# A change to a kernel

A Trainium2 kernel in raw Bass. Each change is traced through the code before it is run; then its result is given, and at the end why.

## The inputs

From the reference program:

~~~python
kernel_name = 'mk_xattn_seq_d1_seqx_r2_659d9c'
~~~

The reference program's inputs, by name, type and shape:

~~~text
x: float32 [4, 2048, 640]
ctx_2048: float32 [4, 128, 1024]
fside_Bx4x4_0: float32 [4, 4, 4]
L0_xattn_w_q: float32 [640, 640]
L0_xattn_w_k: float32 [1024, 640]
L0_xattn_w_v: float32 [1024, 640]
L0_xattn_w_k_ip: float32 [1024, 640]
L0_xattn_w_v_ip: float32 [1024, 640]
L0_xattn_w_out: float32 [640, 640]
L0_xattn_b_out: float32 [640]
~~~

## The kernel

This version passes the check below. Parts that the changes do not touch are left out, as marked.

~~~python
from contextlib import ExitStack
import numpy as np
import concourse.bass as bass
from concourse import mybir
F32 = mybir.dt.float32
F32R = mybir.dt.float32r
ALU = mybir.AluOpType
ACT = mybir.ActivationFunctionType
AX_X = mybir.AxisListType.X
P = 128
B, S, D, C = 4, 2048, 640, 1024
HEADS, DH = 20, 32
KEYS, TEXT, IP = 128, 120, 8
BOXES = 4
W = 512
J = P // DH
G = HEADS // J
RT = W // P
TILES = B * S // W
TPB = S // W
CK = C // P
NEG = -10000.0
SCALE = float(DH) ** -0.5
STACK = 3 * DH + 1
IPROWS = 3 * J * IP
TURNED = IPROWS + J
GRID_W, GRID_H = 64, 32
assert GRID_W * GRID_H == S
def wait(engine, sem, value):
    if isinstance(value, int) and value <= 0:
        return
    engine.wait_ge(sem, value)
def snap(engine, value):
    return value if isinstance(value, int) else engine.snap(value)
def xattn_kernel(nc, xT, ctxT, boxes, gx, gy, ident, wq, wk, wv, wkip, wvip, wo, bo, outT):
    def scratch(name, shape, dt):
        return nc.dram_tensor(name, shape, dt, kind="Internal").ap()
# ... lines 38 to 40 left out
    vip_hi_d = scratch("vip_hi_d", (B, IP, D), F32)
    vip_lo_d = scratch("vip_lo_d", (B, IP, D), F32)
    with ExitStack() as ctx:
        def sb(name, shape, dt=F32, where=None):
            return (where or ctx).enter_context(nc.sbuf_tensor(name, shape, dt))
        def sem(name):
            return ctx.enter_context(nc.semaphore(name))
        wq_hi = sb("wq_hi", [P, G, D], F32R)
        wq_lo = sb("wq_lo", [P, G, D], F32R)
        wo_hi = sb("wo_hi", [P, G, D], F32R)
        wo_lo = sb("wo_lo", [P, G, D], F32R)
        bias = sb("bias", [P, G])
        idn = sb("idn", [P, P])
        mask = sb("mask", [P, TILES * RT, IP])
        x_sb = sb("x_sb", [P, 2 * G * W])
        x_loaded = [sem(f"x_loaded{k}") for k in range(G)]
# ... lines 57 to 59 left out
        attention(nc, ctx, sb, sem, xT, x_sb, x_loaded, outT, wq_hi, wq_lo, wo_hi, wo_lo, bias, idn, mask,
                  kt_hi_d, kt_lo_d, v_d, vip_hi_d, vip_lo_d)
def keys_and_values(nc, ctx, sb, sem, xT, x_sb, x_loaded, ctxT, boxes, gx, gy, ident, wq, wk, wv, wkip, wvip, wo, bo,
                    wq_hi, wq_lo, wo_hi, wo_lo, bias, idn, mask,
                    kt_hi_d, kt_lo_d, v_d, vip_hi_d, vip_lo_d):
    HALF = D // 2
    BANKS = 8
    ALL_TEXT = B * TEXT
    with ExitStack() as temp:
        ctx_sb = sb("ctx_sb", [P, CK, B * KEYS], F32, temp)
        w_a = sb("w_a", [P, CK, D], F32, temp)
        w_b = sb("w_b", [P, CK, D], F32, temp)
        w_c = sb("w_c", [P, CK, D], F32, temp)
        w_raw = sb("w_raw", [P, G, D], F32, temp)
        kt_hi = sb("kt_hi", [P, G, B * KEYS], F32R, temp)
        kt_lo = sb("kt_lo", [P, G, B * KEYS], F32R, temp)
        v_sb = sb("v_sb", [TEXT, B, D], F32, temp)
        vip_hi = sb("vip_hi", [B * IP, D], F32R, temp)
        vip_lo = sb("vip_lo", [B * IP, D], F32R, temp)
        box = sb("box", [P, B, BOXES * 4], F32, temp)
        grid_x = sb("grid_x", [P, 1], F32, temp)
        grid_y = sb("grid_y", [P, B * BOXES, S // P], F32, temp)
        inside = sb("inside", [P, B, S // P, BOXES], F32, temp)
        test_x = sb("test_x", [P, B, BOXES, 2], F32, temp)
        test_y = sb("test_y", [P, 2, S // P], F32, temp)
        anybox = sb("anybox", [P, B, S // P], F32, temp)
        bank = [temp.enter_context(nc.psum_tensor(f"kv_bank{i}", [P, W], F32)) for i in range(BANKS)]
        raw_loaded = [sem("wq_loaded"), sem("wo_loaded")]
        small_loaded = sem("small_loaded")
        chunk_loaded = [sem(f"chunk_loaded{k}") for k in range(CK)]
        w_loaded = {n: sem(f"{n}_loaded") for n in ("wkip", "wv", "wvip")}
        text_used = sem("text_used")
        group_mm = sem("kv_group_mm")
        group_read = sem("kv_group_read")
        group_lo = sem("kv_group_lo")
        raw_hi = sem("raw_hi")
        raw_lo = sem("raw_lo")
        mask_step = sem("mask_step")
        stored = sem("kv_stored")
        K_BANKS, V_BANKS, IP_BANKS = G, 2 * B, 2
        FILLS = K_BANKS + V_BANKS + IP_BANKS
        with nc.Block() as block:
            @block.sync
            def _(sp):
                for k in range(CK):
                    rows = slice(k * P, (k + 1) * P)
                    sp.dma_start(ctx_sb[:, k, :], ctxT[rows, :]).then_inc(chunk_loaded[k], 16)
                    sp.dma_start(w_a[:, k, :], wk[rows, :]).then_inc(chunk_loaded[k], 16)
                sp.dma_start(w_b[:, :, :], wkip.rearrange("(k p) n -> p k n", p=P)).then_inc(w_loaded["wkip"], 16)
                sp.dma_start(w_c[:, :, :], wv.rearrange("(k p) n -> p k n", p=P)).then_inc(w_loaded["wv"], 16)
                sp.dma_start(w_raw[:, :, :], wq.rearrange("(k p) n -> p k n", p=P)).then_inc(raw_loaded[0], 16)
                sp.dma_start(idn[:, :], ident).then_inc(small_loaded, 16)
                sp.dma_start(bias[:, :], bo.rearrange("(p g) -> p g", g=G)).then_inc(small_loaded, 16)
                sp.dma_start(grid_x[:, :], gx).then_inc(small_loaded, 16)
                sp.dma_start(grid_y[:, :, :], gy).then_inc(small_loaded, 16)
                sp.dma_start(box[:, :, :].rearrange("p b n -> p (b n)"),
                             boxes.to_broadcast([P, B * BOXES * 4])).then_inc(small_loaded, 16)
                sp.wait_ge(text_used, 1)
                sp.dma_start(w_a[:, :, :], wvip.rearrange("(k p) n -> p k n", p=P)).then_inc(w_loaded["wvip"], 16)
                sp.wait_ge(raw_hi, 1)
                sp.wait_ge(raw_lo, 1)
                sp.dma_start(w_raw[:, :, :], wo.rearrange("(k p) n -> p k n", p=P)).then_inc(raw_loaded[1], 16)
                for k in range(G):
                    sp.dma_start(x_sb[:, k * W:(k + 1) * W], xT[k * P:(k + 1) * P, 0:W]).then_inc(x_loaded[k], 16)
                sp.wait_ge(group_read, K_BANKS)
                sp.dma_start(kt_hi_d, kt_hi[:, :, :].bitcast(F32)).then_inc(stored, 16)
                sp.wait_ge(group_lo, K_BANKS)
                sp.dma_start(kt_lo_d, kt_lo[:, :, :].bitcast(F32)).then_inc(stored, 16)
                sp.wait_ge(group_read, K_BANKS + V_BANKS)
                sp.dma_start(v_d.rearrange("b p n -> p b n"), v_sb[:, :, :]).then_inc(stored, 16)
                sp.wait_ge(group_read, FILLS)
                sp.dma_start(vip_hi_d.rearrange("b k n -> (b k) n"), vip_hi[:, :].bitcast(F32)).then_inc(stored, 16)
                sp.wait_ge(group_lo, K_BANKS + IP_BANKS)
                sp.dma_start(vip_lo_d.rearrange("b k n -> (b k) n"), vip_lo[:, :].bitcast(F32)).then_inc(stored, 16)
                sp.wait_ge(stored, 5 * 16)
            @block.tensor
            def _(pe):
                for k in range(CK):
                    pe.wait_ge(chunk_loaded[k], 2 * 16)
                    for g in range(G):
                        last = nc.tensor.matmul(bank[g][:, 0:ALL_TEXT], w_a[:, k, g * P:(g + 1) * P],
                                                ctx_sb[:, k, 0:ALL_TEXT], start=k == 0, stop=k == CK - 1)
                last.then_inc(text_used, 1)
                pe.wait_ge(w_loaded["wkip"], 16)
                for g in range(G):
                    for k in range(CK):
                        last = nc.tensor.matmul(bank[g][:, ALL_TEXT:], w_b[:, k, g * P:(g + 1) * P],
                                                ctx_sb[:, k, ALL_TEXT:], start=k == 0, stop=k == CK - 1)
                    last.then_inc(group_mm, 1)
                pe.wait_ge(w_loaded["wv"], 16)
                for n in range(K_BANKS, FILLS):
                    if n >= BANKS:
                        pe.wait_ge(group_read, n - BANKS + 1)
                        pe.wait_ge(group_lo, min(n - BANKS + 1, K_BANKS))
                    half = (n - K_BANKS) % 2
                    if n < K_BANKS + V_BANKS:
                        b = (n - K_BANKS) // 2
                        for k in range(CK):
                            last = nc.tensor.matmul(bank[n % BANKS][0:TEXT, 0:HALF], ctx_sb[:, k, b * TEXT:(b + 1) * TEXT],
                                                    w_c[:, k, half * HALF:(half + 1) * HALF],
                                                    start=k == 0, stop=k == CK - 1)
                    else:
                        pe.wait_ge(w_loaded["wvip"], 16)
                        for k in range(CK):
                            last = nc.tensor.matmul(bank[n % BANKS][0:B * IP, 0:HALF], ctx_sb[:, k, ALL_TEXT:],
                                                    w_a[:, k, half * HALF:(half + 1) * HALF],
                                                    start=k == 0, stop=k == CK - 1)
                    last.then_inc(group_mm, 1)
            @block.scalar
            def _(act):
                def split_raw(i, hi):
                    act.wait_ge(raw_loaded[i], 16)
                    nc.scalar.activation(hi[:, :, :], w_raw[:, :, :], ACT.Copy).then_inc(raw_hi, 1)
                for g in range(G):
                    act.wait_ge(group_mm, g + 1)
                    nc.scalar.activation(kt_hi[:, g, :], bank[g][:, :], ACT.Copy).then_inc(group_read, 1)
                split_raw(0, wq_hi)
                for n in range(K_BANKS, FILLS):
                    act.wait_ge(group_mm, n + 1)
                    half = (n - K_BANKS) % 2
                    part = slice(half * HALF, (half + 1) * HALF)
                    if n < K_BANKS + V_BANKS:
                        nc.scalar.activation(v_sb[:, (n - K_BANKS) // 2, part], bank[n % BANKS][0:TEXT, 0:HALF],
                                             ACT.Copy).then_inc(group_read, 1)
                    else:
                        nc.scalar.activation(vip_hi[:, part], bank[n % BANKS][0:B * IP, 0:HALF],
                                             ACT.Copy).then_inc(group_read, 1)
                    if n == K_BANKS + 1:
                        split_raw(1, wo_hi)
            @block.vector
            def _(dve):
                steps = 0
                def step(instruction):
                    nonlocal steps
                    steps += 1
                    instruction.then_inc(mask_step, 1)
                    dve.wait_ge(mask_step, steps)
                dve.wait_ge(small_loaded, 5 * 16)
                bv = box[:, :, :].rearrange("p b (m c) -> p b m c", m=BOXES)
                nc.vector.tensor_scalar(test_x[:, :, :, 0], bv[:, :, :, 0], grid_x[:, 0:1], None, ALU.is_le)
                step(nc.vector.tensor_scalar(test_x[:, :, :, 1], bv[:, :, :, 2], grid_x[:, 0:1], None, ALU.is_ge))
                step(nc.vector.tensor_tensor(test_x[:, :, :, 0], test_x[:, :, :, 0], test_x[:, :, :, 1], ALU.mult))
                for b in range(B):
                    for m in range(BOXES):
                        nc.vector.tensor_scalar(test_y[:, 0, :], grid_y[:, 0, :], bv[:, b, m, 1:2],
                                                test_x[:, b, m, 0:1], ALU.is_ge, ALU.mult)
                        step(nc.vector.tensor_scalar(test_y[:, 1, :], grid_y[:, 0, :], bv[:, b, m, 3:4],
                                                     None, ALU.is_le))
                        step(nc.vector.tensor_tensor(inside[:, b, :, m], test_y[:, 0, :], test_y[:, 1, :],
                                                     ALU.mult))
                step(nc.vector.tensor_reduce(anybox[:, :, :], inside[:, :, :, :], AX_X, ALU.max))
                rows = mask[:, :, :].rearrange("p (b r) k -> p b r k", b=B)
                for m in range(BOXES):
                    nc.vector.tensor_scalar(rows[:, :, :, m], anybox[:, :, :], NEG, None, ALU.mult)
                step(nc.vector.tensor_scalar(rows[:, :, :, BOXES:IP], inside[:, :, :, :], -NEG, NEG,
                                             ALU.mult, ALU.add))
                for g in range(G):
                    dve.wait_ge(group_read, g + 1)
                    nc.vector.tensor_tensor(kt_lo[:, g, :], bank[g][:, :], kt_hi[:, g, :].bitcast(F32),
                                            ALU.subtract).then_inc(group_lo, 1)
                for i, (hi, lo) in enumerate(((wq_hi, wq_lo), (wo_hi, wo_lo))):
                    dve.wait_ge(raw_loaded[i], 16)
                    dve.wait_ge(raw_hi, i + 1)
                    nc.vector.tensor_tensor(lo[:, :, :], w_raw[:, :, :], hi[:, :, :].bitcast(F32),
                                            ALU.subtract).then_inc(raw_lo, 1)
                for half in range(2):
                    n = K_BANKS + V_BANKS + half
                    dve.wait_ge(group_read, n + 1)
                    part = slice(half * HALF, (half + 1) * HALF)
                    nc.vector.tensor_tensor(vip_lo[:, part], bank[n % BANKS][0:B * IP, 0:HALF],
                                            vip_hi[:, part].bitcast(F32), ALU.subtract).then_inc(group_lo, 1)
def attention(nc, ctx, sb, sem, xT, x_sb, x_loaded, outT, wq_hi, wq_lo, wo_hi, wo_lo, bias, idn, mask,
              kt_hi_d, kt_lo_d, v_d, vip_hi_d, vip_lo_d):
    out_sb = sb("out_sb", [P, 2, W])
    x_hi = sb("x_hi", [P, G, W], F32R)
    x_lo = sb("x_lo", [P, G, W], F32R)
    q_hi = sb("q_hi", [P, 2, W], F32R)
# ... lines 237 to 257 left out
    v_sb = sb("v_now", [TEXT, D])
    vst = sb("vst", [IPROWS, G, P], F32R)
    def psum(name):
        return ctx.enter_context(nc.psum_tensor(name, [P, W], F32))
    q_bank = psum("q_bank")
    a_bank = [psum(f"a_bank{i}") for i in range(2)]
    s_bank = ctx.enter_context(nc.psum_tensor("s_bank", [P, 2, W], F32))
# ... lines 265 to 275 left out
    ipv_mm, turned, out_mm, x_used = sem("ipv_mm"), sem("turned"), sem("out_mm"), sem("x_used")
    q_hi_done, exp_done, rows_copied = sem("q_hi_done"), sem("exp_done"), sem("rows_copied")
    ln_done, rough_done = sem("ln_done"), sem("rough_done")
    ip_exp_done, att_hi_done, x_hi_done = sem("ip_exp_done"), sem("att_hi_done"), sem("x_hi_done")
# ... lines 280 to 285 left out
    ip_p_done, att_lo_done, x_lo_done = sem("ip_p_done"), sem("att_lo_done"), sem("x_lo_done")
    UNITS = TILES * G
    CLEARED = 7
    KB_DMAS, KST_DMAS, V_DMAS, VST_DMAS = 3 * J, 3, 1, 3 * J
    def earlier(t, g, lag):
        return (t, g - lag) if g >= lag else (t - 1, g - lag + G)
    def no_more(count):
        return min(count, UNITS) if isinstance(count, int) else count
    def stores_before(t, m):
        return t * len(range(m % 2, G, 2)) + m // 2
    def x_slot(t, k):
        return (t % 2) * (G * W) + k * W
    def runs(t, g):
        return not isinstance(t, int) or 0 <= t < TILES
    def has_next(t):
        return not isinstance(t, int) or t < TILES - 1
    def batches(t):
        return t // TPB + 1
    def over_tiles(engine, iteration):
        iteration(0)
        with engine.Fori(1, TILES) as t:
            iteration(t)
        iteration(TILES)
    with nc.Block() as block:
        @block.sync
        def _(sp):
            def load_x(t, k):
                column = snap(sp, t * W)
                slot = snap(sp, x_slot(t, k))
                wait(sp, out_done, G * (t - 2) + k + 1)
                sp.dma_start(x_sb[:, bass.ds(slot, W)],
                             xT[k * P:(k + 1) * P, bass.ds(column, W)]).then_inc(x_loaded[k], 16)
            def store(t, m):
                column = snap(sp, t * W)
                sp.wait_ge(out_done, G * t + m + 1)
                sp.dma_start(outT[m * P:(m + 1) * P, bass.ds(column, W)],
                             out_sb[:, m % 2, :]).then_inc(out_stored[m % 2], 16)
            def load_kb(b):
                wait(sp, bound_mm, RT * G * TPB * b)
                for j in range(J):
                    rows = slice(j, P, J)
                    sp.dma_start(kb[rows, :, j * TEXT:(j + 1) * TEXT].bitcast(F32),
                                 kt_hi_d[rows, :, bass.ds(b * TEXT, TEXT)]).then_inc(kb_loaded, 16)
                    at = J * TEXT + j * IP
                    sp.dma_start(kb[rows, :, at:at + IP].bitcast(F32),
                                 kt_hi_d[rows, :, bass.ds(B * TEXT + b * IP, IP)]).then_inc(kb_loaded, 16)
                    sp.dma_start(kb_lo[rows, :, j * IP:(j + 1) * IP].bitcast(F32),
                                 kt_lo_d[rows, :, bass.ds(B * TEXT + b * IP, IP)]).then_inc(kb_loaded, 16)
            def load_kst(b):
                wait(sp, score_mm, 2 * G * TPB * b)
                for i, src in enumerate((kt_hi_d, kt_hi_d, kt_lo_d)):
                    sp.dma_start(kst[i * DH:(i + 1) * DH, :, :, :].bitcast(F32).rearrange("r j g n -> r (j g) n"),
                                 src[:, :, bass.ds(b * TEXT, TEXT)]).then_inc(kst_loaded, 16)
            def load_v(b):
                wait(sp, pv_mm, G * TPB * b)
                sp.dma_start(v_sb[:, :], v_d[b, :, :]).then_inc(v_loaded, 16)
            def load_vst(b):
                wait(sp, ipv_mm, G * TPB * b)
# ... lines 344 to 349 left out
            def iteration(t, batch=None):
                front = runs(t, 0)
                for g in range(G):
                    if g == 0 and batch is not None:
                        load_kb(batch)
                    if g == 2 and batch is not None:
                        load_kst(batch)
                    if g == 3 and batch is not None:
                        load_v(batch)
                    if front:
                        for i, (src, made) in enumerate(((q_hi, q_hi_done), (q_lo, q_lo_done), (q_hi, q_hi_done))):
                            if i < 2:
                                sp.wait_ge(made, G * t + g + 1)
                            sp.dma_start(stack[i * DH:(i + 1) * DH, g, :, :].bitcast(F32), src[:, g % 2, :].bitcast(F32)
                                         ).then_inc(q_stacked[g], 16)
                    if g == 3 and batch is not None:
                        load_vst(batch)
                    if g == 3:
                        for m in range(G):
                            if runs(t - 1, 0):
                                store(t - 1, m)
                            if front and has_next(t):
                                load_x(t + 1, m)
                    ta, ga = earlier(t, g, 1)
                    if runs(ta, ga):
                        sp.wait_ge(rows_copied, G * t + g)
                        sp.dma_start(stack[3 * DH:STACK, ga, :, :].bitcast(F32),
                                     by_row[IPROWS:TURNED, :].bitcast(F32)).then_inc(m_stacked[ga], 16)
# ... lines 378 to 391 left out
        def _(pe):
# ... lines 393 to 449 left out
            def ip_values(t, g):
                pe.wait_ge(sums_read, G * t + g + 1)
                pe.wait_ge(rows_copied, G * t + g + 3)
                if g == 0:
                    pe.wait_ge(vst_loaded, 16 * VST_DMAS * batches(t))
                nc.tensor.matmul(l_bank[:, :], vst[:, g, :], by_row[0:IPROWS, :], start=True, stop=True
                                 ).then_inc(ipv_mm, 1)
            def turn(t, g):
# ... lines 458 to 467 left out
                for rt in range(RT):
                    last = nc.tensor.transpose(t_bank[0:TURNED, rt * P:(rt + 1) * P], by_query[:, rt, :],
                                               idn[:, :])
                last.then_inc(turned, 1)
            def output(t):
                for m in range(G):
# ... lines 474 to 481 left out
                    for k in range(G):
# ... lines 483 to 487 left out
                        last = nc.tensor.matmul(bank[:, :], wo_hi[:, k, cols], att_hi[:, k, :],
                                                start=False, stop=k == G - 1)
                    last.then_inc(out_mm, 1)
            def iteration(t):
                for g in range(G):
                    now, a, s, c = (t, g), earlier(t, g, 1), earlier(t, g, 3), earlier(t, g, 4)
                    if runs(*s):
                        score(*s, 0)
                    if runs(*now):
                        project(*now, 0)
                        project(*now, 1)
                    if runs(*a):
                        bound(*a, 0)
                        bound(*a, 1)
                    if runs(*now):
                        project(*now, 2)
                    if runs(*s):
                        score(*s, 1)
                    if runs(*now):
                        project(*now, 3)
                    if runs(*c):
                        ip_values(*c)
                    if runs(*a):
                        bound(*a, 2)
                    if runs(*now):
                        project(*now, 4)
                    if runs(*a):
                        bound(*a, 3)
                    if g == 3 and runs(t - 1, 0):
                        output(t - 1)
                    if runs(*s):
                        values(*s)
                    if runs(*a) or runs(*s):
                        turn(t, g)
            over_tiles(pe, iteration)
        @block.scalar
        def _(act):
            def exps(t, g, pair):
                u = G * t + g
                act.wait_ge(score_mm, 2 * u + pair + 1)
                wait(act, pv_mm, u)
                nc.scalar.activation(probs[:, 2 * pair:2 * pair + 2, :], s_bank[0:TEXT, :, :], ACT.Exp,
                                     scale=SCALE).then_inc(exp_done, 1)
            def copy_rows(t, g):
                u = G * t + g
                act.wait_ge(turned, u)
                wait(act, ipv_mm, u - 3)
                tp, gp = earlier(t, g, 2)
                if runs(tp, gp):
                    act.wait_ge(m_stacked[gp], 16 * (tp + 1))
                nc.scalar.activation(by_row[:, :], t_bank[0:TURNED, :], ACT.Copy).then_inc(rows_copied, 1)
            def att_high(t, g):
                act.wait_ge(att_done, G * t + g + 1)
                wait(act, out_mm, G * t)
                nc.scalar.activation(att_hi[:, g, :], att[:, :], ACT.Copy).then_inc(att_hi_done, 1)
            def q_high(t, g):
                u = G * t + g
                act.wait_ge(q_mm, u + 1)
                lag = 1 if g == 0 else 2
                wait(act, bound_mm, RT * (u - lag + 1))
                tp, gp = earlier(t, g, lag)
                if runs(tp, gp):
                    act.wait_ge(q_stacked[gp], 3 * 16 * (tp + 1))
                nc.scalar.activation(q_hi[:, g % 2, :], q_bank[:, :], ACT.Copy).then_inc(q_hi_done, 1)
            def rough_reciprocal(t, g):
                u = G * t + g
                act.wait_ge(pv_mm, u + 1)
                wait(act, refined, u)
                nc.scalar.activation(rough[:, :], l_bank[:, :], ACT.Ln).then_inc(ln_done, 1)
                act.wait_ge(ln_done, u + 1)
                nc.scalar.activation(rough[:, :], rough[:, :], ACT.Exp, scale=-1.0).then_inc(rough_done, 1)
            def ip_exps(t, g):
                u = G * t + g
                act.wait_ge(ip_sub_done, u + 1)
                wait(act, ip_norm_done, u)
                nc.scalar.activation(ip_e[:, :, :], ip_x[:, :, :], ACT.Exp).then_inc(ip_exp_done, 1)
            def x_high(t, k):
                slot = snap(act, x_slot(t, k))
                act.wait_ge(x_loaded[k], 16 * (t + 1))
                if k < G - 1:
                    wait(act, x_used, (G - 1) * (t - 1) + k + 1)
                else:
                    wait(act, q_mm, G * t)
                nc.scalar.activation(x_hi[:, k, :], x_sb[:, bass.ds(slot, W)], ACT.Copy).then_inc(x_hi_done, 1)
            def iteration(t):
                for g in range(G):
                    now, a, s, c = (t, g), earlier(t, g, 1), earlier(t, g, 3), earlier(t, g, 4)
                    split = g == G - 1 and has_next(t)
                    if runs(*s):
                        exps(*s, 0)
                    if split:
                        x_high(t + 1, 0)
                    if runs(*s):
                        exps(*s, 1)
                    if split:
                        x_high(t + 1, 1)
                    if runs(*c):
                        att_high(*c)
                    if split:
                        x_high(t + 1, 2)
                        x_high(t + 1, 3)
                    if runs(*now):
                        q_high(*now)
                    if split:
                        x_high(t + 1, 4)
                    if runs(*s):
                        rough_reciprocal(*s)
                    if runs(*a) or runs(*s):
                        copy_rows(t, g)
                    if runs(*a):
                        ip_exps(*a)
            nc.scalar.preload_act_table_set("natural_log_exp_and_others")
            for k in range(G):
                x_high(0, k)
            iteration(0)
            with act.Fori(1, TILES - 1) as t:
                iteration(t)
            iteration(TILES - 1)
            iteration(TILES)
        @block.vector
        def _(dve):
            def read_bound(t, g, rt):
                u = G * t + g
                bank = a_bank[rt % 2]
                dve.wait_ge(bound_mm, RT * u + rt + 1)
                if rt == 0:
                    wait(dve, turned, u)
                    wait(dve, ip_sub_done, u)
                nc.vector.tensor_reduce(by_query[:, rt, IPROWS:TURNED],
                                        bank[:, 0:J * TEXT].rearrange("p (j n) -> p j n", j=J), AX_X, ALU.max,
# ... lines 618 to 623 left out
            def ip_sums(t, g):
                u = G * t + g
                dve.wait_ge(ip_exp_done, u + 1)
                wait(dve, ip_rec_done, u)
                nc.vector.tensor_reduce(ip_sum[:, :], ip_e[:, :, :], AX_X, ALU.add).then_inc(ip_sum_done, 1)
                wait(dve, ip_norm_done, u)
                dve.wait_ge(ip_sum_done, u + 1)
                nc.vector.reciprocal(ip_rec[:, :], ip_sum[:, :]).then_inc(ip_rec_done, 1)
            def scale_values(t, g):
                u = G * t + g
                dve.wait_ge(rough_done, u + 1)
                wait(dve, att_lo_done, u)
                nc.vector.tensor_tensor(att[:, :], l_bank[:, :], rough[:, :], ALU.mult).then_inc(sums_read, 1)
                dve.wait_ge(sums_read, u + 1)
                nc.vector.scalar_tensor_tensor(att[:, :], att[:, :], 2.0, rough[:, :], ALU.subtract, ALU.mult,
                                               reverse0=True).then_inc(refined, 1)
                dve.wait_ge(refined, u + 1)
                nc.vector.tensor_tensor(att[:, :], pv_bank[:, :], att[:, :], ALU.mult).then_inc(scaled_done, 1)
            def add_ip(t, g):
                u = G * t + g
                dve.wait_ge(ipv_mm, u + 1)
                dve.wait_ge(scaled_done, u + 1)
                nc.vector.tensor_tensor(att[:, :], l_bank[:, :], att[:, :], ALU.add).then_inc(att_done, 1)
            def ip_shift(t, g):
                u = G * t + g
                dve.wait_ge(bound_read, RT * (u + 1))
                nc.vector.tensor_reduce(ip_max[:, :], ip_s[:, :, :], AX_X, ALU.max).then_inc(ip_max_done, 1)
                wait(dve, ip_exp_done, u)
                dve.wait_ge(ip_max_done, u + 1)
                nc.vector.tensor_tensor(ip_x[:, :, :], ip_s[:, :, :],
                                        ip_max[:, :].unsqueeze(2).to_broadcast([P, RT * J, IP]),
                                        ALU.subtract).then_inc(ip_sub_done, 1)
            def q_low(t, g):
                u = G * t + g
                dve.wait_ge(q_hi_done, u + 1)
                nc.vector.tensor_tensor(q_lo[:, g % 2, :], q_bank[:, :], q_hi[:, g % 2, :].bitcast(F32),
                                        ALU.subtract).then_inc(q_lo_done, 1)
            def finish(t):
                for m in range(G):
                    residual = x_sb[:, bass.ds(snap(dve, x_slot(t, m)), W)]
                    wait(dve, out_stored[m % 2], 16 * stores_before(t, m))
                    dve.wait_ge(out_mm, G * t + m + 1)
                    bank = q_bank if m % 2 else t_bank
                    nc.vector.scalar_tensor_tensor(out_sb[:, m % 2, :], bank[:, :], bias[:, m:m + 1], residual,
                                                   ALU.add, ALU.add).then_inc(out_done, 1)
            def iteration(t):
                for g in range(G):
                    now, a, i, c = (t, g), earlier(t, g, 1), earlier(t, g, 2), earlier(t, g, 4)
                    if runs(*c):
                        scale_values(*c)
                    if runs(*a):
                        read_bound(*a, 0)
                        read_bound(*a, 1)
                    if runs(*i):
                        ip_sums(*i)
                    if runs(*c):
                        add_ip(*c)
                    if runs(*a):
                        read_bound(*a, 2)
                        read_bound(*a, 3)
                        ip_shift(*a)
                    if runs(*now):
                        q_low(*now)
                    if g == 3 and runs(t - 1, 0):
                        finish(t - 1)
            nc.vector.memset(ones[:, :], 1.0).then_inc(cleared, 1)
            nc.vector.memset(by_query[:, :, :], 0.0).then_inc(cleared, 1)
            nc.vector.memset(kst[3 * DH:STACK, :, :, :].bitcast(F32), 1.0).then_inc(cleared, 1)
            over_tiles(dve, iteration)
        @block.gpsimd
        def _(pool):
            def ip_norm(t, g):
                u = G * t + g
                pool.wait_ge(ip_rec_done, u + 1)
                wait(pool, ip_p_done, u)
                nc.gpsimd.tensor_tensor(ip_n[:, :, :].rearrange("p r (j n) -> p (r j) n", j=J), ip_e[:, :, :],
                                        ip_rec[:, :].unsqueeze(2).to_broadcast([P, RT * J, IP]),
                                        ALU.mult).then_inc(ip_norm_done, 1)
            def ip_split(t, g):
                u = G * t + g
                pool.wait_ge(ip_norm_done, u + 1)
                pool.wait_ge(turned, u + 2)
                hi, lo, again = (by_query[:, :, i * J * IP:(i + 1) * J * IP] for i in range(3))
                unit = one[:, :].unsqueeze(2).to_broadcast([P, RT, J * IP])
                nc.gpsimd.tensor_tensor(hi.bitcast(F32R), ip_n[:, :, :], unit, ALU.mult).then_inc(ip_hi_done, 1)
                nc.gpsimd.tensor_tensor(again.bitcast(F32R), ip_n[:, :, :], unit, ALU.mult).then_inc(ip_hi_done, 1)
                pool.wait_ge(ip_hi_done, 2 * (u + 1))
                nc.gpsimd.tensor_tensor(lo.bitcast(F32R), ip_n[:, :, :], hi, ALU.subtract).then_inc(ip_p_done, 1)
            def att_low(t, g):
                pool.wait_ge(att_hi_done, G * t + g + 1)
                nc.gpsimd.tensor_tensor(att_lo[:, g, :], att[:, :], att_hi[:, g, :].bitcast(F32),
                                        ALU.subtract).then_inc(att_lo_done, 1)
            def x_low(t, k):
                place = x_sb[:, bass.ds(snap(pool, x_slot(t, k)), W)]
                pool.wait_ge(x_hi_done, G * t + k + 1)
                nc.gpsimd.tensor_tensor(x_lo[:, k, :], place, x_hi[:, k, :].bitcast(F32),
                                        ALU.subtract).then_inc(x_lo_done, 1)
            def iteration(t):
                for g in range(G):
                    i, s, c = earlier(t, g, 2), earlier(t, g, 3), earlier(t, g, 4)
                    split = g == G - 1 and has_next(t)
                    if runs(*s):
                        ip_split(*s)
                    if split:
                        x_low(t + 1, 0)
                    if runs(*i):
                        ip_norm(*i)
                    if split:
                        x_low(t + 1, 1)
                    if runs(*c):
                        att_low(*c)
                    if split:
                        for k in range(2, G):
                            x_low(t + 1, k)
            nc.gpsimd.memset(kb[:, :, :].bitcast(F32), 0.0).then_inc(cleared, 1)
            nc.gpsimd.memset(kb_lo[:, :, :].bitcast(F32), 0.0).then_inc(cleared, 1)
            nc.gpsimd.memset(vst[:, :, :].bitcast(F32), 0.0).then_inc(cleared, 1)
            nc.gpsimd.memset(one[:, :], 1.0).then_inc(cleared, 1)
            pool.wait_ge(cleared, CLEARED)
            for k in range(G):
                x_low(0, k)
            iteration(0)
            with pool.Fori(1, TILES - 1) as t:
                iteration(t)
            iteration(TILES - 1)
            iteration(TILES)
def kernel(**inputs):
    import concourse.bacc as bacc
    from concourse.bass_utils import run_bass_kernel_spmd
    def a(name):
        return np.asarray(inputs[name])
    def by_feature(w):
        return np.ascontiguousarray(w.reshape(w.shape[0], G, J, DH).transpose(0, 1, 3, 2).reshape(w.shape[0], D))
# ... lines 757 to 777 left out
    args = [nc.dram_tensor(n, v.shape, mybir.dt.from_np(v.dtype), kind="ExternalInput").ap()
            for n, v in arrays.items()]
    args.append(nc.dram_tensor("outT", (D, B * S), F32, kind="ExternalOutput").ap())
# ... lines 781 to 784 left out
~~~

## The check

Each version is built for the chip and then run in the instruction-level simulator with its race detector on. The run must end, and the outputs must be finite and agree with the reference within bounds. A version can fail by a data race, a semaphore race, a deadlock, NaN or inf, wrong values, a read of memory that it has not written, or a refusal by the build. The simulator fills memory that was never written with NaN and refuses most reads of bytes that still belong to an earlier tile.

## Change 1, to the kernel above

~~~diff
--- before.py
+++ after.py
@@ -63,8 +63,10 @@
                     wq_hi, wq_lo, wo_hi, wo_lo, bias, idn, mask,
                     kt_hi_d, kt_lo_d, v_d, vip_hi_d, vip_lo_d):
     HALF = D // 2
-    BANKS = 8
-    ALL_TEXT = B * TEXT
+    ALL_TEXT, ALL_IP = B * TEXT, B * IP
+    V_FILLS = 2 * B
+    G_LEFT = (G + 1) // 2
+    IP_PARTS = (slice(0, G_LEFT * P), slice(G_LEFT * P, D))
     with ExitStack() as temp:
         ctx_sb = sb("ctx_sb", [P, CK, B * KEYS], F32, temp)
         w_a = sb("w_a", [P, CK, D], F32, temp)
@@ -74,8 +76,9 @@
         kt_hi = sb("kt_hi", [P, G, B * KEYS], F32R, temp)
         kt_lo = sb("kt_lo", [P, G, B * KEYS], F32R, temp)
         v_sb = sb("v_sb", [TEXT, B, D], F32, temp)
-        vip_hi = sb("vip_hi", [B * IP, D], F32R, temp)
-        vip_lo = sb("vip_lo", [B * IP, D], F32R, temp)
+        k_ip = sb("k_ip", [2 * ALL_IP, G_LEFT * P], F32, temp)
+        vip_hi = sb("vip_hi", [P, G_LEFT * P], F32R, temp)
+        vip_lo = sb("vip_lo", [P, G_LEFT * P], F32R, temp)
         box = sb("box", [P, B, BOXES * 4], F32, temp)
         grid_x = sb("grid_x", [P, 1], F32, temp)
         grid_y = sb("grid_y", [P, B * BOXES, S // P], F32, temp)
@@ -83,21 +86,26 @@
         test_x = sb("test_x", [P, B, BOXES, 2], F32, temp)
         test_y = sb("test_y", [P, 2, S // P], F32, temp)
         anybox = sb("anybox", [P, B, S // P], F32, temp)
-        bank = [temp.enter_context(nc.psum_tensor(f"kv_bank{i}", [P, W], F32)) for i in range(BANKS)]
+        k_bank = [temp.enter_context(nc.psum_tensor(f"k_bank{g}", [P, W], F32)) for g in range(G)]
+        spare = [temp.enter_context(nc.psum_tensor(f"kv_bank{i}", [P, W], F32)) for i in range(8 - G)]
+        ip_bank, turn_bank = k_bank[1], k_bank[2]
+        v_bank = [*spare, k_bank[0], k_bank[3], k_bank[4], *spare[0:2]]
+        EARLY_FILLS = len(spare) + 1
         raw_loaded = [sem("wq_loaded"), sem("wo_loaded")]
         small_loaded = sem("small_loaded")
         chunk_loaded = [sem(f"chunk_loaded{k}") for k in range(CK)]
         w_loaded = {n: sem(f"{n}_loaded") for n in ("wkip", "wv", "wvip")}
-        text_used = sem("text_used")
-        group_mm = sem("kv_group_mm")
-        group_read = sem("kv_group_read")
-        group_lo = sem("kv_group_lo")
+        key_mm, key_hi, key_lo = sem("key_mm"), sem("key_hi"), sem("key_lo")
+        value_mm, value_read = sem("value_mm"), sem("value_read")
+        ip_mm, k_ip_copied, k_ip_turned = sem("ip_mm"), sem("k_ip_copied"), sem("k_ip_turned")
+        v_ip_hi, v_ip_lo = sem("v_ip_hi"), sem("v_ip_lo")
         raw_hi = sem("raw_hi")
         raw_lo = sem("raw_lo")
         mask_step = sem("mask_step")
         stored = sem("kv_stored")
-        K_BANKS, V_BANKS, IP_BANKS = G, 2 * B, 2
-        FILLS = K_BANKS + V_BANKS + IP_BANKS
+        def turned_groups(bank):
+            both = bank[:, 0:G_LEFT * 2 * ALL_IP].rearrange("p (g h n) -> p g h n", g=G_LEFT, h=2)
+            return both[:, :, 0, :], both[:, 0:G - G_LEFT, 1, :]
         with nc.Block() as block:
             @block.sync
             def _(sp):
@@ -105,86 +113,112 @@
                     rows = slice(k * P, (k + 1) * P)
                     sp.dma_start(ctx_sb[:, k, :], ctxT[rows, :]).then_inc(chunk_loaded[k], 16)
                     sp.dma_start(w_a[:, k, :], wk[rows, :]).then_inc(chunk_loaded[k], 16)
-                sp.dma_start(w_b[:, :, :], wkip.rearrange("(k p) n -> p k n", p=P)).then_inc(w_loaded["wkip"], 16)
                 sp.dma_start(w_c[:, :, :], wv.rearrange("(k p) n -> p k n", p=P)).then_inc(w_loaded["wv"], 16)
-                sp.dma_start(w_raw[:, :, :], wq.rearrange("(k p) n -> p k n", p=P)).then_inc(raw_loaded[0], 16)
                 sp.dma_start(idn[:, :], ident).then_inc(small_loaded, 16)
                 sp.dma_start(bias[:, :], bo.rearrange("(p g) -> p g", g=G)).then_inc(small_loaded, 16)
                 sp.dma_start(grid_x[:, :], gx).then_inc(small_loaded, 16)
                 sp.dma_start(grid_y[:, :, :], gy).then_inc(small_loaded, 16)
                 sp.dma_start(box[:, :, :].rearrange("p b n -> p (b n)"),
                              boxes.to_broadcast([P, B * BOXES * 4])).then_inc(small_loaded, 16)
-                sp.wait_ge(text_used, 1)
+                sp.dma_start(w_raw[:, :, :], wq.rearrange("(k p) n -> p k n", p=P)).then_inc(raw_loaded[0], 16)
+                sp.dma_start(w_b[:, :, :], wkip.rearrange("(k p) n -> p k n", p=P)).then_inc(w_loaded["wkip"], 16)
+                sp.wait_ge(key_mm, G)
                 sp.dma_start(w_a[:, :, :], wvip.rearrange("(k p) n -> p k n", p=P)).then_inc(w_loaded["wvip"], 16)
+                for k in range(G):
+                    sp.dma_start(x_sb[:, k * W:(k + 1) * W], xT[k * P:(k + 1) * P, 0:W]).then_inc(x_loaded[k], 16)
                 sp.wait_ge(raw_hi, 1)
                 sp.wait_ge(raw_lo, 1)
                 sp.dma_start(w_raw[:, :, :], wo.rearrange("(k p) n -> p k n", p=P)).then_inc(raw_loaded[1], 16)
-                for k in range(G):
-                    sp.dma_start(x_sb[:, k * W:(k + 1) * W], xT[k * P:(k + 1) * P, 0:W]).then_inc(x_loaded[k], 16)
-                sp.wait_ge(group_read, K_BANKS)
+                sp.wait_ge(key_hi, G + 2)
                 sp.dma_start(kt_hi_d, kt_hi[:, :, :].bitcast(F32)).then_inc(stored, 16)
-                sp.wait_ge(group_lo, K_BANKS)
+                sp.wait_ge(key_lo, G + 2)
                 sp.dma_start(kt_lo_d, kt_lo[:, :, :].bitcast(F32)).then_inc(stored, 16)
-                sp.wait_ge(group_read, K_BANKS + V_BANKS)
+                for part, sem_made, dst in ((vip_hi, v_ip_hi, vip_hi_d), (vip_lo, v_ip_lo, vip_lo_d)):
+                    sp.wait_ge(sem_made, 1)
+                    for i, cols in enumerate(IP_PARTS):
+                        rows = slice((2 + i) * ALL_IP, (3 + i) * ALL_IP)
+                        sp.dma_start(dst.rearrange("b k n -> (b k) n")[:, cols],
+                                     part[rows, 0:cols.stop - cols.start].bitcast(F32)).then_inc(stored, 16)
+                sp.wait_ge(value_read, V_FILLS)
                 sp.dma_start(v_d.rearrange("b p n -> p b n"), v_sb[:, :, :]).then_inc(stored, 16)
-                sp.wait_ge(group_read, FILLS)
-                sp.dma_start(vip_hi_d.rearrange("b k n -> (b k) n"), vip_hi[:, :].bitcast(F32)).then_inc(stored, 16)
-                sp.wait_ge(group_lo, K_BANKS + IP_BANKS)
-                sp.dma_start(vip_lo_d.rearrange("b k n -> (b k) n"), vip_lo[:, :].bitcast(F32)).then_inc(stored, 16)
-                sp.wait_ge(stored, 5 * 16)
+                sp.wait_ge(stored, 7 * 16)
             @block.tensor
             def _(pe):
+                def value(n):
+                    b, half = n // 2, n % 2
+                    for k in range(CK):
+                        last = nc.tensor.matmul(v_bank[n][0:TEXT, 0:HALF], ctx_sb[:, k, b * TEXT:(b + 1) * TEXT],
+                                                w_c[:, k, half * HALF:(half + 1) * HALF],
+                                                start=k == 0, stop=k == CK - 1)
+                    last.then_inc(value_mm, 1)
                 for k in range(CK):
                     pe.wait_ge(chunk_loaded[k], 2 * 16)
                     for g in range(G):
-                        last = nc.tensor.matmul(bank[g][:, 0:ALL_TEXT], w_a[:, k, g * P:(g + 1) * P],
-                                                ctx_sb[:, k, 0:ALL_TEXT], start=k == 0, stop=k == CK - 1)
-                last.then_inc(text_used, 1)
+                        mm = nc.tensor.matmul(k_bank[g][:, 0:ALL_TEXT], w_a[:, k, g * P:(g + 1) * P],
+                                              ctx_sb[:, k, 0:ALL_TEXT], start=k == 0, stop=k == CK - 1)
+                        if k == CK - 1:
+                            mm.then_inc(key_mm, 1)
+                pe.wait_ge(w_loaded["wv"], 16)
+                for n in range(EARLY_FILLS):
+                    if n == EARLY_FILLS - 1:
+                        pe.wait_ge(key_hi, G)
+                        pe.wait_ge(key_lo, G)
+                    value(n)
                 pe.wait_ge(w_loaded["wkip"], 16)
-                for g in range(G):
-                    for k in range(CK):
-                        last = nc.tensor.matmul(bank[g][:, ALL_TEXT:], w_b[:, k, g * P:(g + 1) * P],
-                                                ctx_sb[:, k, ALL_TEXT:], start=k == 0, stop=k == CK - 1)
-                    last.then_inc(group_mm, 1)
-                pe.wait_ge(w_loaded["wv"], 16)
-                for n in range(K_BANKS, FILLS):
-                    if n >= BANKS:
-                        pe.wait_ge(group_read, n - BANKS + 1)
-                        pe.wait_ge(group_lo, min(n - BANKS + 1, K_BANKS))
-                    half = (n - K_BANKS) % 2
-                    if n < K_BANKS + V_BANKS:
-                        b = (n - K_BANKS) // 2
-                        for k in range(CK):
-                            last = nc.tensor.matmul(bank[n % BANKS][0:TEXT, 0:HALF], ctx_sb[:, k, b * TEXT:(b + 1) * TEXT],
-                                                    w_c[:, k, half * HALF:(half + 1) * HALF],
-                                                    start=k == 0, stop=k == CK - 1)
-                    else:
-                        pe.wait_ge(w_loaded["wvip"], 16)
-                        for k in range(CK):
-                            last = nc.tensor.matmul(bank[n % BANKS][0:B * IP, 0:HALF], ctx_sb[:, k, ALL_TEXT:],
-                                                    w_a[:, k, half * HALF:(half + 1) * HALF],
-                                                    start=k == 0, stop=k == CK - 1)
-                    last.then_inc(group_mm, 1)
+                pe.wait_ge(w_loaded["wvip"], 16)
+                for k in range(CK):
+                    for i, (w, cols) in enumerate((w, cols) for w in (w_b, w_a) for cols in IP_PARTS):
+                        last = nc.tensor.matmul(ip_bank[i * ALL_IP:(i + 1) * ALL_IP, 0:cols.stop - cols.start],
+                                                ctx_sb[:, k, ALL_TEXT:], w[:, k, cols],
+                                                start=k == 0, stop=k == CK - 1)
+                last.then_inc(ip_mm, 1)
+                value(EARLY_FILLS)
+                pe.wait_ge(small_loaded, 5 * 16)
+                pe.wait_ge(k_ip_copied, 1)
+                for g in range(G_LEFT):
+                    sides = 2 if g < G - G_LEFT else 1
+                    last = nc.tensor.transpose(turn_bank[:, g * 2 * ALL_IP:(g * 2 + sides) * ALL_IP],
+                                               k_ip[0:sides * ALL_IP, g * P:(g + 1) * P],
+                                               idn[0:sides * ALL_IP, 0:sides * ALL_IP])
+                last.then_inc(k_ip_turned, 1)
+                for n in range(EARLY_FILLS + 1, V_FILLS):
+                    if n > EARLY_FILLS + 1:
+                        pe.wait_ge(value_read, n - EARLY_FILLS - 1)
+                    value(n)
             @block.scalar
             def _(act):
                 def split_raw(i, hi):
                     act.wait_ge(raw_loaded[i], 16)
                     nc.scalar.activation(hi[:, :, :], w_raw[:, :, :], ACT.Copy).then_inc(raw_hi, 1)
+                nc.scalar.preload_act_table_set("natural_log_exp_and_others")
                 for g in range(G):
-                    act.wait_ge(group_mm, g + 1)
-                    nc.scalar.activation(kt_hi[:, g, :], bank[g][:, :], ACT.Copy).then_inc(group_read, 1)
+                    act.wait_ge(key_mm, g + 1)
+                    nc.scalar.activation(kt_hi[:, g, 0:ALL_TEXT], k_bank[g][:, 0:ALL_TEXT],
+                                         ACT.Copy).then_inc(key_hi, 1)
                 split_raw(0, wq_hi)
-                for n in range(K_BANKS, FILLS):
-                    act.wait_ge(group_mm, n + 1)
-                    half = (n - K_BANKS) % 2
-                    part = slice(half * HALF, (half + 1) * HALF)
-                    if n < K_BANKS + V_BANKS:
-                        nc.scalar.activation(v_sb[:, (n - K_BANKS) // 2, part], bank[n % BANKS][0:TEXT, 0:HALF],
-                                             ACT.Copy).then_inc(group_read, 1)
-                    else:
-                        nc.scalar.activation(vip_hi[:, part], bank[n % BANKS][0:B * IP, 0:HALF],
-                                             ACT.Copy).then_inc(group_read, 1)
-                    if n == K_BANKS + 1:
+                for n in range(V_FILLS):
+                    if n == EARLY_FILLS:
+                        act.wait_ge(ip_mm, 1)
+                        for i in range(2):
+                            width = IP_PARTS[i].stop - IP_PARTS[i].start
+                            rows = slice(i * ALL_IP, (i + 1) * ALL_IP)
+                            copied = nc.scalar.activation(k_ip[rows, 0:width], ip_bank[rows, 0:width], ACT.Copy)
+                        copied.then_inc(k_ip_copied, 1)
+                        for i in (2, 3):
+                            width = IP_PARTS[i - 2].stop - IP_PARTS[i - 2].start
+                            rows = slice(i * ALL_IP, (i + 1) * ALL_IP)
+                            made = nc.scalar.activation(vip_hi[rows, 0:width], ip_bank[rows, 0:width], ACT.Copy)
+                        made.then_inc(v_ip_hi, 1)
+                    act.wait_ge(value_mm, n + 1)
+                    half = n % 2
+                    nc.scalar.activation(v_sb[:, n // 2, half * HALF:(half + 1) * HALF],
+                                         v_bank[n][0:TEXT, 0:HALF], ACT.Copy).then_inc(value_read, 1)
+                    if n == EARLY_FILLS:
+                        act.wait_ge(k_ip_turned, 1)
+                        left, right = turned_groups(turn_bank)
+                        nc.scalar.activation(kt_hi[:, 0:G_LEFT, ALL_TEXT:], left, ACT.Copy).then_inc(key_hi, 1)
+                        nc.scalar.activation(kt_hi[:, G_LEFT:G, ALL_TEXT:], right, ACT.Copy).then_inc(key_hi, 1)
+                    if n == EARLY_FILLS + 1:
                         split_raw(1, wo_hi)
             @block.vector
             def _(dve):
@@ -194,6 +228,11 @@
                     steps += 1
                     instruction.then_inc(mask_step, 1)
                     dve.wait_ge(mask_step, steps)
+                def split_raw(i, hi, lo):
+                    dve.wait_ge(raw_loaded[i], 16)
+                    dve.wait_ge(raw_hi, i + 1)
+                    nc.vector.tensor_tensor(lo[:, :, :], w_raw[:, :, :], hi[:, :, :].bitcast(F32),
+                                            ALU.subtract).then_inc(raw_lo, 1)
                 dve.wait_ge(small_loaded, 5 * 16)
                 bv = box[:, :, :].rearrange("p b (m c) -> p b m c", m=BOXES)
                 nc.vector.tensor_scalar(test_x[:, :, :, 0], bv[:, :, :, 0], grid_x[:, 0:1], None, ALU.is_le)
@@ -214,20 +253,24 @@
                 step(nc.vector.tensor_scalar(rows[:, :, :, BOXES:IP], inside[:, :, :, :], -NEG, NEG,
                                              ALU.mult, ALU.add))
                 for g in range(G):
-                    dve.wait_ge(group_read, g + 1)
-                    nc.vector.tensor_tensor(kt_lo[:, g, :], bank[g][:, :], kt_hi[:, g, :].bitcast(F32),
-                                            ALU.subtract).then_inc(group_lo, 1)
-                for i, (hi, lo) in enumerate(((wq_hi, wq_lo), (wo_hi, wo_lo))):
-                    dve.wait_ge(raw_loaded[i], 16)
-                    dve.wait_ge(raw_hi, i + 1)
-                    nc.vector.tensor_tensor(lo[:, :, :], w_raw[:, :, :], hi[:, :, :].bitcast(F32),
-                                            ALU.subtract).then_inc(raw_lo, 1)
-                for half in range(2):
-                    n = K_BANKS + V_BANKS + half
-                    dve.wait_ge(group_read, n + 1)
-                    part = slice(half * HALF, (half + 1) * HALF)
-                    nc.vector.tensor_tensor(vip_lo[:, part], bank[n % BANKS][0:B * IP, 0:HALF],
-                                            vip_hi[:, part].bitcast(F32), ALU.subtract).then_inc(group_lo, 1)
+                    dve.wait_ge(key_hi, g + 1)
+                    nc.vector.tensor_tensor(kt_lo[:, g, 0:ALL_TEXT], k_bank[g][:, 0:ALL_TEXT],
+                                            kt_hi[:, g, 0:ALL_TEXT].bitcast(F32), ALU.subtract).then_inc(key_lo, 1)
+                split_raw(0, wq_hi, wq_lo)
+                dve.wait_ge(v_ip_hi, 1)
+                for i in (2, 3):
+                    width = IP_PARTS[i - 2].stop - IP_PARTS[i - 2].start
+                    rows = slice(i * ALL_IP, (i + 1) * ALL_IP)
+                    made = nc.vector.tensor_tensor(vip_lo[rows, 0:width], ip_bank[rows, 0:width],
+                                                   vip_hi[rows, 0:width].bitcast(F32), ALU.subtract)
+                made.then_inc(v_ip_lo, 1)
+                for i, (groups, turned) in enumerate(zip((slice(0, G_LEFT), slice(G_LEFT, G)),
+                                                         turned_groups(turn_bank))):
+                    dve.wait_ge(key_hi, G + 1 + i)
+                    nc.vector.tensor_tensor(kt_lo[:, groups, ALL_TEXT:], turned,
+                                            kt_hi[:, groups, ALL_TEXT:].bitcast(F32), ALU.subtract
+                                            ).then_inc(key_lo, 1)
+                split_raw(1, wo_hi, wo_lo)
 def attention(nc, ctx, sb, sem, xT, x_sb, x_loaded, outT, wq_hi, wq_lo, wo_hi, wo_lo, bias, idn, mask,
               kt_hi_d, kt_lo_d, v_d, vip_hi_d, vip_lo_d):
     out_sb = sb("out_sb", [P, 2, W])
@@ -596,7 +639,6 @@
                         copy_rows(t, g)
                     if runs(*a):
                         ip_exps(*a)
-            nc.scalar.preload_act_table_set("natural_log_exp_and_others")
             for k in range(G):
                 x_high(0, k)
             iteration(0)
@@ -686,6 +728,10 @@
                         q_low(*now)
                     if g == 3 and runs(t - 1, 0):
                         finish(t - 1)
+            for k in range(G):
+                dve.wait_ge(x_hi_done, k + 1)
+                nc.vector.tensor_tensor(x_lo[:, k, :], x_sb[:, k * W:(k + 1) * W], x_hi[:, k, :].bitcast(F32),
+                                        ALU.subtract).then_inc(x_lo_done, 1)
             nc.vector.memset(ones[:, :], 1.0).then_inc(cleared, 1)
             nc.vector.memset(by_query[:, :, :], 0.0).then_inc(cleared, 1)
             nc.vector.memset(kst[3 * DH:STACK, :, :, :].bitcast(F32), 1.0).then_inc(cleared, 1)
@@ -740,8 +786,6 @@
             nc.gpsimd.memset(vst[:, :, :].bitcast(F32), 0.0).then_inc(cleared, 1)
             nc.gpsimd.memset(one[:, :], 1.0).then_inc(cleared, 1)
             pool.wait_ge(cleared, CLEARED)
-            for k in range(G):
-                x_low(0, k)
             iteration(0)
             with pool.Fori(1, TILES - 1) as t:
                 iteration(t)
~~~

### Trace

1. Hunks in order.
- Constants: ALL_TEXT=480, ALL_IP=32, V_FILLS=8, G_LEFT=3, IP_PARTS=(0:384, 384:640).
- SBUF: new `k_ip` [64,384]; `vip_hi`, `vip_lo` become [128,384].
- PSUM: `k_bank` 5, `spare` 3; `ip_bank`=k1, `turn_bank`=k2; `v_bank`=[s0,s1,s2,k0,k3,k4,s0,s1]; EARLY_FILLS=4.
- Semaphores: key_mm/hi/lo, value_mm/read, ip_mm, k_ip_copied, k_ip_turned, v_ip_hi/lo; helper `turned_groups`.
- SP: loads reordered, new waits, four vip stores, `stored` 7*16.
- PE: `value(n)`, four quadrant groups into `ip_bank`, transposes of `k_ip` into `turn_bank`.
- ACT: table preload moved here; new copies.
- DVE: `split_raw`, key low, vip low, turned low.
- attention: preload removed; tile-0 `x_low` moves from GpSimd to DVE.

2. Are banks free when reused? `value(0..2)` write fresh spares. Before n=3: `pe.wait_ge(key_hi, G)`, `pe.wait_ge(key_lo, G)`. At that point only the five text copies and five text subtracts can have incremented them, since the later increments need `k_ip_turned`. So k0..k4 are released for value(3)=k0, ip=k1, turn=k2, value(4)=k3, value(5)=k4. n=6 writes s0 after `value_read >= 1`, n=7 writes s1 after `value_read >= 2`: the reads of fills 0 and 1. Closed by those waits.

3. Key phase. `key_mm` rises on the k=7 matmul of each g. ACT reads k_bank[g] at g+1 while PE writes other banks; DVE reads it after `key_hi >= g+1`, when ACT is finished with that bank. The Trainium skill, TensorE page, states that matmuls start and end in program order, so `sp.wait_ge(key_mm, G)` covers every read of wk before wvip overwrites `w_a`.

4. Four groups open in `ip_bank`, each `start=k == 0`. Outputs sit at partitions 0, 32, 64, 96, 32 rows each, widths 384, 256, 384, 256 (≤512). The Trainium skill, PSUM page, says a first matmul clears bits only in the quadrants it writes and that groups in different quadrants are independent. All operands span 128 rows, so these are column tiles of one row tile. Output start partitions are multiples of 32. Accumulation holds. Both weights are waited for (`wkip`, `wvip`).

5. Never-written bytes? `k_ip[32:64, 256:384]` is not written. Transposes: g=0, sides 2, reads [0:64, 0:128] into turn columns 0:64; g=1, sides 2, reads [0:64,128:256] into 64:128; g=2, sides 1, reads [0:32, 256:384] into 128:160. The hole is avoided. `left` reads 0:32, 64:96, 128:160; `right` reads 32:64, 96:128; 160:192 is untouched. Vip copies, subtracts and stores use rows 64:96 width 384 and rows 96:128 width 256 throughout. All read bytes have a writer.

6. Values. `k_ip` rows 0:32 hold wkip columns 0:384 (groups 0..2), rows 32:64 columns 384:640 (groups 3, 4). Transpose g gives h=0 as group g, h=1 as group 3+g. `kt_hi[:, 0:3, 480:]` takes `left`, `kt_hi[:, 3:5, 480:]` takes `right`. The store writes rows 64:96 to columns 0:384, rows 96:128 to 384:640, from `w_a`=wvip. Value fill n maps to b=n//2, half=n%2 on both PE and ACT. Layouts match the old ones.

7. `ip_bank` readers. ACT waits `ip_mm`, makes four copies, and `v_ip_hi` is on the last. DVE reads only after `v_ip_hi`, so no two engines meet in that bank. The first vip copy (rows 64:96) carries no increment; its `vip_hi` write is covered only through the next ACT instruction's increment, likewise the first `k_ip` copy and first `vip_lo` subtract. The Trainium skill, PSUM page, calls the ScalarE and VectorE queues strict FIFO; the increment fires on completion of the later instruction, and the unchanged mask code leans on the same pairing with `test_x[..., 0]`. A small risk, not a shown fault.

8. `turn_bank` readers. PE finishes before `k_ip_turned`. ACT:
`activation(kt_hi[:, 0:G_LEFT, ALL_TEXT:], left, ...).then_inc(key_hi, 1)` makes key_hi 6;
`activation(kt_hi[:, G_LEFT:G, ALL_TEXT:], right, ...).then_inc(key_hi, 1)` makes it 7.
DVE, i=0: `dve.wait_ge(key_hi, G + 1 + i)` is 6, then it reads `left` from k2 on all 128 partitions. Is the ACT read of `right` finished by then? Count 6 is met as soon as the `left` copy completes, and the `right` copy follows directly on ACT, reading the same bank on all four quadrants. Before this wait DVE has waited on `v_ip_hi` only, which ACT raises earlier than both copies. The `right` copy waits for nothing from DVE. So the DVE read of `left` and the ACT read of `right` are unordered accesses of two engines to one bank and quadrant. The columns are disjoint and both are reads, but the PSUM page cited in step 4 states that ScalarE read with VectorE read collides even on disjoint columns. The timing makes the overlap likely: DVE is released just as the second copy runs. This is a bank conflict. For i=1 the wait is 7 and the read is ordered.

9. Deadlock? ACT order: keys, split 0, value 0..3, ip copies, value 4, turned, value 5, split 1, values 6, 7. PE: ip needs wvip, which SP issues after key_mm 5; transposes need `k_ip_copied`, given after `ip_mm`. DVE waits `small_loaded`, issued with no prior wait. The wo load needs raw_hi 1 and raw_lo 1, both reached before any later dependence. PE n=6, 7 need value_read 1, 2, long met. SP key_hi 7, key_lo 7 and value_read 8 are the totals; `stored` counts 2+4+1=7 DMAs. No cycle.

10. Other ACT/DVE bank pairs: value banks are read by ACT alone; DVE reads k1 while ACT reads k3 and k2. Different banks.

11. attention. DVE waits `x_hi_done >= k+1` and produces `x_lo_done` 1..5 as GpSimd did. ACT's `x_high(0,k)` needs only `x_loaded`. GpSimd's `cleared` wait needs DVE's memsets, now after those subtracts, which do not depend on GpSimd. GpSimd's first increments of `x_lo_done` follow that wait, so counts stay ordered. The consumer in `project` is left out. Copy is in every table set, so the preload move is harmless. The F32R output from DVE has the form of `kt_lo`.

12. SBUF: vip pair shrinks from 5120 to 3072 bytes, `k_ip` adds 1536; no growth. PSUM stays 8 banks.

13. Weighing. Counts, layouts and written bytes hold. The one printed defect is step 8: a wait of 6 where ACT still reads `turn_bank`. It is unordered on every schedule and likely to overlap in time. Lesser risks are a build objection to the column-tiled fp32 matmuls or the uncounted first copies. The forecast is a PSUM bank conflict reported as a data race, with a pass possible if read-against-read goes unflagged.

Verdict before the run: it fails with a data race (chance of passing: 36 in 100).

### Result

The version failed with a data race.

~~~text
PsumBankConflict: PSUM bank conflict (core 0): DVE READ(k_bank2) and the earlier Activation READ(k_bank2) both use PSUM bank 2, partitions 0-31, and nothing orders them: the earlier instruction is Activation instruction #17 and engine DVE is only synchronized with Activation instructions through #16.
Prior Instruction I-289 : ACT Activation out=[dt.float32r@kt_hi_set+2016:[[2560, 128], [512, 2], [1, 32]]] in=[dt.float32@k_bank2_set+32:[[512, 128], [64, 2], [1, 32]], 0, 1, 0] func=ActivationFunctionType.Copy  update:S[key_hi]++1
Current Instruction I-411 : DVE TensorTensor wait:S[key_hi]>=6 out=[dt.float32r@kt_lo_set+480:[[2560, 128], [512, 3], [1, 32]]] in=[dt.float32@k_bank2_set:[[512, 128], [64, 3], [1, 32]], dt.float32@kt_hi_set+480:[[2560, 128], [512, 3], [1, 32]]] op=AluOpType.subtract  update:S[key_lo]++1
~~~

## Trying a fix

Step 8 found this fault. I-411, the DVE subtract of `left`, waits for `key_hi` 6 and so knows Activation through #16; I-289, #17, copies `right` from `k_bank2` and brings the seventh count. A repair must make the first DVE read wait for `G + 2`.

~~~diff
--- before.py
+++ after.py
@@ -267,5 +267,5 @@
                 for i, (groups, turned) in enumerate(zip((slice(0, G_LEFT), slice(G_LEFT, G)),
                                                          turned_groups(turn_bank))):
-                    dve.wait_ge(key_hi, G + 1 + i)
+                    dve.wait_ge(key_hi, G + 2)
                     nc.vector.tensor_tensor(kt_lo[:, groups, ALL_TEXT:], turned,
                                             kt_hi[:, groups, ALL_TEXT:].bitcast(F32), ALU.subtract
~~~

Count 7 comes from the `right` copy, the last ACT access to `turn_bank`, so both DVE reads of that bank follow both ACT reads. ACT needs nothing from these two subtracts before that count, so no cycle arises; totals are unchanged. The bank `ip_bank` already has its DVE reads behind ACT's last copy. What remains is a fault hidden later, above all in the attention part, where the readers of `x_lo` are partly left out. Chance of passing: 88 in 100.

The patched version passed the check.

The run confirms that a wait for 7 ends the conflict and that no later fault shows in the check; the patched version was not run on a chip. The patch cures the fault. The try said that a repair must raise this wait, which is too strong: the `right` copy could instead wait for the first subtract's count, `key_lo` at `G + 1`, and no cycle would arise. The patch gives up only the first subtract's start after the `left` copy, an overlap within one bank. The second wait for `G + 2` repeats the first and holds nothing back. No other printed line shows the same slip.

## Why change 1 failed

The deciding rule is in the Trainium skill, PSUM — Partial Sum Buffer: two engines that access one bank and quadrant at the same time collide, read against read and disjoint columns included. In the earlier passing kernel each fill of a bank had one scalar copy, so `dve.wait_ge(group_read, g + 1)` covered all scalar use of that fill. On a chip an overlap raises a collision error and mostly returns wrong data by that page; how often the two overlap was not measured.

The trace in hindsight. Step 8 decided it. One sentence of step 8 is too narrow: before that wait the vector engine has waited not on `v_ip_hi` only but also on `key_hi` up to 5 and `raw_hi` 1, which the scalar engine likewise raises before both copies, so the finding stands. Step 11 leaned on the left-out `project` and said so. The patched version keeps the four quadrant groups in `ip_bank` (step 4) and the first copies without an increment (step 7), so the build and the simulator accept them; that settles nothing about the chip. The doubt in step 13 about read against read going unflagged is settled: the check flags it.

To carry over. Where two engines access one PSUM bank and quadrant, check that every pair of accesses from different engines is ordered, in either direction, reads included. A wait that counts only the instruction whose data it needs can leave the other engine's next access to that bank unordered.
